# A change to a kernel

A Trainium2 kernel in raw Bass. Each change is traced through the code before it is run; then its result is given, and at the end why.

## The inputs

The reference program's inputs, by name, type and shape:

~~~text
dense_ctx: float32 [1024, 16]
ids: int32 [1024, 32]
tbl_0: float32 [125000, 32]
tbl_1: float32 [125000, 32]
tbl_2: float32 [125000, 32]
tbl_3: float32 [1250, 32]
tbl_4: float32 [1000, 32]
tbl_5: float32 [1000, 32]
tbl_6: float32 [1250, 32]
tbl_7: float32 [12500, 32]
tbl_8: float32 [1250, 32]
tbl_9: float32 [125000, 32]
tbl_10: float32 [1000, 32]
tbl_11: float32 [125000, 32]
tbl_12: float32 [1000, 32]
tbl_13: float32 [12500, 32]
tbl_14: float32 [1250, 32]
tbl_15: float32 [12500, 32]
tbl_16: float32 [12500, 32]
tbl_17: float32 [1250, 32]
tbl_18: float32 [1250, 32]
tbl_19: float32 [125000, 32]
tbl_20: float32 [125000, 32]
tbl_21: float32 [12500, 32]
tbl_22: float32 [12500, 32]
tbl_23: float32 [1250, 32]
tbl_24: float32 [1000, 32]
tbl_25: float32 [1000, 32]
tbl_26: float32 [12500, 32]
tbl_27: float32 [1250, 32]
tbl_28: float32 [1250, 32]
tbl_29: float32 [1000, 32]
tbl_30: float32 [1000, 32]
tbl_31: float32 [1250, 32]
W_top1: float32 [272, 512]
b_top1: float32 [512]
W_top2: float32 [512, 256]
b_top2: float32 [256]
W_top3: float32 [256, 1]
L0_rec_filter_0: float32 [1, 1024, 128]
L0_rec_filter_1: float32 [1, 4096, 128]
~~~

## The kernel

This version passes the check below.

~~~python
from contextlib import ExitStack
import concourse.bass as bass
from concourse import mybir
F32 = mybir.dt.float32
F32R = mybir.dt.float32r
BF16 = mybir.dt.bfloat16
I32 = mybir.dt.int32
U32 = mybir.dt.uint32
ALU = mybir.AluOpType
ACT = mybir.ActivationFunctionType
AX = mybir.AxisListType
P = 128
FIELDS = 32
DIM = 32
BATCH = 1024
N1 = 128
N2 = 128
COLS = 512
B_TILE = COLS // DIM
TILES = BATCH // B_TILE
BLOCKS = BATCH // P
T_BLOCK = TILES // BLOCKS
PARTS = 3
XROWS = PARTS * FIELDS
H_CHUNK = 4
M_CHUNK = P // H_CHUNK
GROUPS = FIELDS // H_CHUNK
MG = N1 // M_CHUNK
GCOLS = MG * COLS
SHIFTS = FIELDS // 2 // H_CHUNK
HALF = FIELDS // 2
KINDS = "PVPFPPFP"
LEAD = {"P": 5, "V": 5, "F": 2}
FULL = [g for g in range(GROUPS) if KINDS[g] == "F"]
SPLIT = [g for g in range(GROUPS) if KINDS[g] != "F"]
ON_POOL = [g for g in range(GROUPS) if KINDS[g] == "P"]
ON_DVE = [g for g in range(GROUPS) if KINDS[g] == "V"]
Z_RING = 3
HI_RING = 4
LO_RING = 3
MAKES = [[((s + LEAD[kind]) // GROUPS, g) for kind in "FVP" for g in range(GROUPS)
          if KINDS[g] == kind and (s + LEAD[kind]) % GROUPS == g] for s in range(GROUPS)]
ORDER = [made for step in MAKES for made in step]
AHEAD_OF = {g: ahead for ahead, g in ORDER}
FIRST = [g for ahead, g in ORDER if ahead]
LAST = [g for ahead, g in ORDER if not ahead]
assert [g for _, g in ORDER if g in SPLIT] == sorted(SPLIT, key=lambda g: (AHEAD_OF[g], g))
TOP1 = 512
TOP2 = 256
CTX = 16
def ring_slot(parity, g, size):
    return (len(SPLIT) * parity + SPLIT.index(g)) % size
def slot_before(parity, g, size):
    at = len(SPLIT) * parity + SPLIT.index(g)
    back = next(n for n in range(1, 2 * len(SPLIT) + 1) if (at - n) % (2 * len(SPLIT)) % size == at % size)
    r = SPLIT.index(g) - back
    return -(r // len(SPLIT)), SPLIT[r % len(SPLIT)]
def build_dlrm(nc, ctx_t, ids, tables, w_top1, b_top1, w_top2, b_top2, w_top3, filt0, filt0_t, filt1, selectors, out):
    es = ExitStack()
    with es:
        def sb(name, shape, dt):
            return es.enter_context(nc.sbuf_tensor(name, shape, dt))
        def sem(name):
            return es.enter_context(nc.semaphore(name))
        ids_sb = sb("ids_sb", [P, BLOCKS, FIELDS], I32)
        idx_now = sb("idx_now", [P, FIELDS], I32)
        emb = sb("emb", [P, FIELDS, DIM], F32)
        emb_t = sb("emb_t", [P, DIM, 32], F32)
        parts = sb("parts", [P, PARTS, 2, DIM, B_TILE], BF16)
        xs = sb("xs", [XROWS, 2 * T_BLOCK * COLS], BF16)
        sel = sb("sel", [XROWS, 14, P], BF16)
        rep = sb("rep", [P, COLS], F32)
        z1 = sb("z1", [P, MG, COLS], F32)
        z1_half = sb("z1_half", [3 * 32, COLS], F32)
        half_hl = sb("half_hl", [3 * 32, COLS], F32R)
        w0_lhh = sb("w0_lhh", [3 * 32, N1], F32R)
        w0 = sb("w0", [P, SHIFTS + 1, N1], F32)
        w1_hi = sb("w1_hi", [P, GROUPS, MG, N2], F32R)
        w1_lo = sb("w1_lo", [P, GROUPS, MG, N2], F32R)
        w1_full = sb("w1_full", [P, len(FULL), MG, N2], F32)
        prev = sb("prev", [P, 2, MG, COLS], F32)
        z = sb("z", [P, Z_RING + 1, GCOLS], F32)
        z_hi = sb("z_hi", [P, HI_RING, GCOLS], F32R)
        z_lo = sb("z_lo", [P, LO_RING, GCOLS], F32R)
        cur2 = sb("cur2", [P, DIM, B_TILE], F32)
        sums = sb("sums", [P, 2, BATCH], F32)
        bias1 = sb("bias1", [P, TOP1 // P], F32)
        bias2 = sb("bias2", [P, TOP2 // P], F32)
        w3 = sb("w3", [P, TOP2 // P], F32)
        w0_t = z[:, Z_RING, 0:(SHIFTS + 1) * N1].rearrange("p (s n) -> p s n", n=N1)
        t1_w = z[:, 0, 0:2 * TOP1].rearrange("p (k n) -> p k n", k=2)
        t1_wc = z[0:CTX, 0, 2 * TOP1:3 * TOP1]
        t2_w = z[:, 1, 0:4 * TOP2].rearrange("p (k n) -> p k n", k=4)
        ctx_sb = z[0:CTX, 1, 4 * TOP2:4 * TOP2 + BATCH]
        emb_tiles = emb_t[:].rearrange("p d (s b) -> p s d b", s=2)
        y = emb_t[0:1, :, :].rearrange("p d b -> p (d b)")
        ps = es.enter_context(nc.psum_tensor("ps", [P, 8, COLS], F32))
        X_BANK, S_BANK, ACC1, ACC2 = 0, 2, 4, 6
        ids_in = sem("ids_in")
        w0_in = sem("w0_in")
        w1_in = sem("w1_in")
        sel_in = sem("sel_in")
        small_in = sem("small_in")
        tower_in = sem("tower_in")
        idx_ready = sem("idx_ready")
        gathered = sem("gathered")
        emb_taken = sem("emb_taken")
        part_ready = sem("part_ready")
        rest_ready = sem("rest_ready")
        parts_ready = sem("parts_ready")
        xs_first = sem("xs_first")
        xs_ready = sem("xs_ready")
        sel_ready = sem("sel_ready")
        w0_ready = sem("w0_ready")
        w1_hi_ready = sem("w1_hi_ready")
        w1_lo_ready = sem("w1_lo_ready")
        s_ready = sem("s_ready")
        rep_ready = sem("rep_ready")
        z1_ready = sem("z1_ready")
        half_hi = sem("half_hi")
        half_lo = sem("half_lo")
        w0_hi = sem("w0_hi")
        w0_lo = sem("w0_lo")
        l1_done = sem("l1_done")
        relu1_done = sem("relu1_done")
        sum1_done = sem("sum1_done")
        turned = [sem(f"turned_{x}") for x in ("even", "odd")]
        x_ready = sem("x_ready")
        z_ready = sem("z_ready")
        hi_ready = sem("hi_ready")
        lo_pool = sem("lo_pool")
        lo_dve = sem("lo_dve")
        mm_done = sem("mm_done")
        acc2_free = sem("acc2_free")
        cur2_free = sem("cur2_free")
        t_mm = sem("t_mm")
        t_act = sem("t_act")
        y_out = sem("y_out")
        TURN_DMAS = 2 * (MG - 1)
        XS_DMAS = 4 * PARTS
        def spread_to(k):
            return 16 * XS_DMAS * k + 16 * (XS_DMAS - PARTS)
        def groups_to(t, g):
            return GROUPS * t + (g + 1)
        def made_to(t, g):
            if isinstance(t, int) and t == 0 and AHEAD_OF[g]:
                return FIRST.index(g) + 1
            if isinstance(t, int) and t == TILES - 1 and not AHEAD_OF[g]:
                return len(FIRST) + GROUPS * t + LAST.index(g) + 1
            return GROUPS * (t - AHEAD_OF[g]) + (len(FIRST) + ORDER.index((AHEAD_OF[g], g)) + 1)
        def rank(kind, t, g):
            return len(kind) * t + (kind.index(g) + 1)
        def z_slot(parity, g):
            return Z_RING if g in FULL else ring_slot(parity, g, Z_RING)
        def x_bank(t, g):
            order = FIRST.index(g) if isinstance(t, int) and t == 0 and AHEAD_OF[g] else (
                len(FIRST) + LAST.index(g) if isinstance(t, int) and t == TILES - 1 and not AHEAD_OF[g] else
                len(FIRST) + ORDER.index((AHEAD_OF[g], g)))
            return X_BANK + order % 2
        def reused(t, g, size):
            return not (isinstance(t, int) and slot_before(t % 2, g, size)[0] > t)
        def makes(t, parity, s):
            return [(t + ahead, g, parity ^ ahead) for ahead, g in MAKES[s]
                    if not (ahead and isinstance(t, int) and t == TILES - 1)]
        def at_start(t):
            return isinstance(t, int) and t == 0
        def every_tile(eng, tile):
            tile(0, 0, True)
            with eng.Fori(0, (TILES - 4) // 2) as i:
                tile(2 * i + 1, 1, True)
                tile(2 * i + 2, 0, True)
            tile(TILES - 3, 1, True)
            tile(TILES - 2, 0, False)
            tile(TILES - 1, 1, False)
        def every_tile_by_block(eng, tile):
            tile(0, 0, True)
            with eng.Fori(0, BLOCKS - 1) as k:
                tile(T_BLOCK * k + 1, 1, True)
                tile(T_BLOCK * k + 2, 0, True, k + 1)
                with eng.Fori(0, 3) as i:
                    tile(T_BLOCK * k + 2 * i + 3, 1, True)
                    tile(T_BLOCK * k + 2 * i + 4, 0, True)
            with eng.Fori(0, 2) as i:
                tile(TILES - T_BLOCK + 2 * i + 1, 1, True)
                tile(TILES - T_BLOCK + 2 * i + 2, 0, True)
            tile(TILES - 3, 1, True)
            tile(TILES - 2, 0, False)
            tile(TILES - 1, 1, False)
        block = es.enter_context(nc.Block())
        @block.sync
        def _(sp):
            sp.dma_start(ids_sb[:], ids.rearrange("(k p) f -> p k f", p=P)).then_inc(ids_in, 16)
            sp.dma_start(z[0:XROWS, 2, 0:14 * P], selectors).then_inc(sel_in, 16)
            sp.dma_start(w0[:], filt0).then_inc(w0_in, 16)
            sp.dma_start(w0_t, filt0_t).then_inc(w0_in, 16)
            sp.dma_start(z[:, 0:2, :], filt1.rearrange("p (r c) -> p r c", r=2)).then_inc(w1_in, 16)
            for n, g in enumerate(FULL):
                sp.dma_start(w1_full[:, n, :, :].rearrange("p m n -> p (m n)"),
                             filt1[:, g * MG * N2:(g + 1) * MG * N2]).then_inc(small_in, 16)
            with nc.allow_non_contiguous_dma(reason="a few hundred bias and weight elements"):
                sp.dma_start(bias1[:], b_top1.rearrange("(c p) -> p c", p=P)).then_inc(small_in, 16)
                sp.dma_start(bias2[:], b_top2.rearrange("(c p) -> p c", p=P)).then_inc(small_in, 16)
                sp.dma_start(w3[:], w_top3.rearrange("(c p) o -> p (c o)", p=P)).then_inc(small_in, 16)
            def value(x):
                return x if isinstance(x, int) else sp.snap(x)
            def spread_parts(k):
                ready = value(k + 1)
                places = [value((k % 2) * (T_BLOCK * COLS) + q * 2 * COLS) for q in range(4)]
                sp.wait_ge(parts_ready, ready)
                for q, at in enumerate(places):
                    for part in range(PARTS):
                        sp.dma_start(xs[part * FIELDS:(part + 1) * FIELDS, bass.ds(at, 2 * COLS)],
                                     parts[q * 32:(q + 1) * 32, part, :, :, :].rearrange("p s d b -> p (s d b)")
                                     ).then_inc(xs_first if isinstance(k, int) and q == 0 else xs_ready, 16)
            def turn_prev(t, parity):
                ready = value(t + 1)
                sp.wait_ge(relu1_done, ready)
                for turn in range(1, MG):
                    cut = P - turn * M_CHUNK
                    sp.dma_start(prev[0:cut, parity, turn, :],
                                 prev[turn * M_CHUNK:P, parity, 0, :]).then_inc(turned[parity], 16)
                    sp.dma_start(prev[cut:P, parity, turn, :],
                                 prev[0:turn * M_CHUNK, parity, 0, :]).then_inc(turned[parity], 16)
            spread_parts(0)
            turn_prev(0, 0)
            turn_prev(1, 1)
            def tile(t, parity, more, block=None):
                if not at_start(t) and not (isinstance(t, int) and t == TILES - 1):
                    turn_prev(t + 1, 1 - parity)
                if block is not None:
                    spread_parts(block)
            every_tile_by_block(sp, tile)
            for g in SPLIT[-3:-1]:
                if g in ON_POOL:
                    sp.wait_ge(lo_pool, rank(ON_POOL, TILES - 1, g))
                else:
                    sp.wait_ge(lo_dve, rank(ON_DVE, TILES - 1, g))
            sp.dma_start(t1_w, w_top1[0:2 * P, :].rearrange("(k p) n -> p k n", p=P)).then_inc(tower_in, 16)
            sp.dma_start(t1_wc, w_top1[2 * P:2 * P + CTX, :]).then_inc(tower_in, 16)
            sp.dma_start(ctx_sb, ctx_t).then_inc(tower_in, 16)
            sp.dma_start(t2_w, w_top2.rearrange("(k p) n -> p k n", p=P)).then_inc(tower_in, 16)
            sp.wait_ge(t_act, 14)
            sp.dma_start(out.rearrange("b o -> o b"), y).then_inc(y_out, 16)
            sp.wait_ge(y_out, 16)
        @block.gpsimd
        def _(pool):
            def gather(k, fields, idx):
                for f in fields:
                    nc.gpsimd.indirect_dma_start(
                        emb[:, f, :], None, tables[f],
                        bass.IndirectOffsetOnAxis(idx[:, f:f + 1].bitcast(U32), 0)).then_inc(gathered, 16)
            pool.wait_ge(ids_in, 16)
            gather(0, range(FIELDS), ids_sb[:, 0, :])
            nc.gpsimd.tensor_copy(idx_now[:], ids_sb[:, 1, :]).then_inc(idx_ready, 1)
            pool.wait_ge(idx_ready, 1)
            pool.wait_ge(emb_taken, 1)
            gather(1, range(29), idx_now)
            def low_part(t, g, parity):
                if g not in ON_POOL:
                    return
                pool.wait_ge(hi_ready, rank(SPLIT, t, g))
                back, used = slot_before(parity, g, LO_RING)
                if reused(t, g, LO_RING):
                    pool.wait_ge(mm_done, groups_to(t - back, used))
                nc.gpsimd.tensor_tensor(z_lo[:, ring_slot(parity, g, LO_RING), :], z[:, z_slot(parity, g), :],
                                        z_hi[:, ring_slot(parity, g, HI_RING), :].bitcast(F32),
                                        ALU.subtract).then_inc(lo_pool, 1)
            for g in FIRST:
                low_part(0, g, 0)
            def tile(t, parity, k=None, fields=()):
                left = list(fields)
                for s in range(GROUPS):
                    for made in makes(t, parity, s):
                        low_part(*made)
                        if left and made[1] in ON_POOL:
                            gather(k, [left.pop(0)], idx_now)
                if left:
                    gather(k, left, idx_now)
            shares = [5, 5, 5, 5, 5, 4, 3, 0]
            by_tile = [range(sum(shares[:n]), sum(shares[:n + 1])) for n in range(T_BLOCK)]
            def half_before(k):
                for n in range(2):
                    tile(T_BLOCK * k + n + 1, (n + 1) % 2, k + 1, by_tile[6 + n])
            def half_after(k, more):
                if more:
                    pool.wait_ge(gathered, 16 * FIELDS * (k + 2))
                    nc.gpsimd.tensor_copy(idx_now[:], ids_sb[:, bass.ds(k + 2, 1), :].rearrange(
                        "p o f -> p (o f)")).then_inc(idx_ready, 1)
                    pool.wait_ge(idx_ready, k + 2)
                    pool.wait_ge(emb_taken, k + 2)
                for n in range(6):
                    tile(T_BLOCK * k + n + 3, (n + 1) % 2, k + 2, by_tile[n] if more else ())
            tile(0, 0)
            with pool.Fori(0, BLOCKS - 2) as k:
                half_before(k)
                half_after(k, True)
            half_before(BLOCKS - 2)
            half_after(BLOCKS - 2, False)
            with pool.Fori(0, (T_BLOCK - 2) // 2) as i:
                tile(TILES - T_BLOCK + 2 * i + 1, 1)
                tile(TILES - T_BLOCK + 2 * i + 2, 0)
            tile(TILES - 1, 1)
        @block.scalar
        def _(act):
            act.wait_ge(sel_in, 16)
            nc.scalar.activation(sel[:].rearrange("p k n -> p (k n)"), z[0:XROWS, 2, 0:14 * P],
                                 ACT.Copy).then_inc(sel_ready, 1)
            act.wait_ge(w0_ready, 1)
            nc.scalar.activation(w0_lhh[:], w0[0:96, SHIFTS, :], ACT.Copy).then_inc(w0_hi, 1)
            act.wait_ge(w1_in, 16)
            nc.scalar.activation(w1_hi[:].rearrange("p (r g) m n -> p r (g m n)", r=2), z[:, 0:2, :],
                                 ACT.Copy).then_inc(w1_hi_ready, 1)
            act.wait_ge(w1_hi_ready, 1)
            act.sem_inc(acc2_free, 2)
            def take_rep(t, first=False):
                act.wait_ge(s_ready, 4 * t + 1)
                if not first:
                    act.wait_ge(z1_ready, 3 * t)
                nc.scalar.activation(rep[:], ps[:, S_BANK, :], ACT.Copy).then_inc(rep_ready, 1)
            def relu1(t, parity, first=False):
                act.wait_ge(l1_done, t + 1)
                if not first:
                    act.wait_ge(z_ready, made_to(t - 2, LAST[-1]))
                    act.wait_ge(turned[parity], 16 * TURN_DMAS * (t // 2))
                    act.wait_ge(sum1_done, t - 1)
                nc.scalar.activation(prev[:, parity, 0, :], ps[:, ACC1 + parity, :], ACT.Relu).then_inc(relu1_done, 1)
            def relu2(t, parity):
                act.wait_ge(mm_done, GROUPS * (t + 1))
                act.wait_ge(cur2_free, t + 1)
                nc.scalar.activation(cur2[:].rearrange("p d b -> p (d b)"), ps[:, ACC2 + parity, :],
                                     ACT.Relu).then_inc(acc2_free, 1)
            def high_part(t, g, parity):
                if g not in SPLIT:
                    return
                act.wait_ge(z_ready, made_to(t, g))
                back, used = slot_before(parity, g, HI_RING)
                if reused(t, g, HI_RING):
                    act.wait_ge(mm_done, groups_to(t - back, used))
                nc.scalar.activation(z_hi[:, ring_slot(parity, g, HI_RING), :], z[:, z_slot(parity, g), :],
                                     ACT.Copy).then_inc(hi_ready, 1)
            def high_half(t, first=False):
                act.wait_ge(z1_ready, 3 * t + 3)
                if not first:
                    act.wait_ge(l1_done, t)
                nc.scalar.activation(half_hl[:], z1_half[:], ACT.Copy).then_inc(half_hi, 1)
            def cast_part(k, part):
                if part == 0:
                    act.wait_ge(emb_taken, k + 1)
                    if not isinstance(k, int):
                        act.wait_ge(xs_ready, spread_to(k - 1))
                else:
                    act.wait_ge(rest_ready, 2 * k + part)
                nc.scalar.activation(parts[:, part, :, :, :], emb_tiles, ACT.Copy).then_inc(
                    parts_ready if part == PARTS - 1 else part_ready, 1)
            for part in range(PARTS):
                cast_part(0, part)
            for t in range(2):
                take_rep(t, t == 0)
                high_half(t, t == 0)
                relu1(t, t, True)
            for g in FIRST:
                high_part(0, g, 0)
            def tile(t, parity, more, block=None):
                for s in range(GROUPS):
                    if block is not None and s in (3, 5, 7):
                        cast_part(block, s // 2 - 1)
                    if s == 0 and not at_start(t) and not (isinstance(t, int) and t == TILES - 1):
                        relu1(t + 1, 1 - parity)
                    if more and s == 0:
                        take_rep(t + 2)
                    if s == 1 and not at_start(t):
                        relu2(t - 1, 1 - parity)
                    for made in makes(t, parity, s):
                        high_part(*made)
                    if more and s == 4:
                        high_half(t + 2)
            every_tile_by_block(act, tile)
            relu2(TILES - 1, 1)
            act.wait_ge(small_in, 16 * (3 + len(FULL)))
            act.wait_ge(mm_done, GROUPS * TILES)
            for half in range(2):
                for o in range(4):
                    act.wait_ge(t_mm, 4 * half + o + 1)
                    nc.scalar.activation(z[:, 2 + half, o * COLS:(o + 1) * COLS], ps[:, 4 * half + o, :],
                                         ACT.Relu, bias=bias1[:, o:o + 1]).then_inc(t_act, 1)
            for half in range(2):
                for o in range(2):
                    act.wait_ge(t_mm, 8 + 2 * half + o + 1)
                    nc.scalar.activation(z1[:, 2 * half + o, :], ps[:, 2 * half + o, :],
                                         ACT.Relu, bias=bias2[:, o:o + 1]).then_inc(t_act, 1)
            for half in range(2):
                act.wait_ge(t_mm, 12 + half + 1)
                nc.scalar.activation(y[0:1, half * COLS:(half + 1) * COLS], ps[0:1, 4 + half, :],
                                     ACT.Copy).then_inc(t_act, 1)
        @block.vector
        def _(dve):
            def take_emb(k):
                dve.wait_ge(gathered, 16 * FIELDS * (k + 1))
                if not isinstance(k, int):
                    dve.wait_ge(parts_ready, k)
                nc.vector.transpose(emb_t[:], emb[:].rearrange("p h d -> p d h")).then_inc(emb_taken, 1)
            def take_rest(k, part):
                dve.wait_ge(part_ready, 2 * k + part + 1)
                nc.vector.tensor_tensor(emb_tiles, emb_tiles, parts[:, part, :, :, :],
                                        ALU.subtract).then_inc(rest_ready, 1)
            def z1_part(t, n, first=False):
                dve.wait_ge(s_ready, 4 * t + 2 + n)
                if n == 0:
                    dve.wait_ge(rep_ready, t + 1)
                    if not first:
                        dve.wait_ge(l1_done, t)
                if n < 2:
                    nc.vector.tensor_tensor(z1[:, 2 * n:2 * n + 2, :], ps[:, S_BANK:S_BANK + 2, :],
                                            rep[:, None, :].to_broadcast([P, 2, COLS]), ALU.mult).then_inc(z1_ready, 1)
                else:
                    nc.vector.tensor_tensor(z1_half[:], ps[0:96, S_BANK, :], rep[0:96, :],
                                            ALU.mult).then_inc(z1_ready, 1)
            def sum1(t, parity):
                dve.wait_ge(relu1_done, t + 1)
                nc.vector.tensor_reduce(sums[:, 0, bass.ds(B_TILE * t, B_TILE)],
                                        prev[:, parity, 0, :].rearrange("p (d b) -> p b d", d=DIM),
                                        AX.X, ALU.add).then_inc(sum1_done, 1)
            def sum2(t):
                dve.wait_ge(acc2_free, t + 3)
                nc.vector.tensor_reduce(sums[:, 1, bass.ds(B_TILE * t, B_TILE)],
                                        cur2[:].rearrange("p d b -> p b d"), AX.X, ALU.add).then_inc(cur2_free, 1)
            def product(t, g, parity):
                dve.wait_ge(x_ready, made_to(t, g))
                if g == FIRST[0]:
                    dve.wait_ge(turned[parity], 16 * TURN_DMAS * (t // 2 + 1))
                if g in FULL:
                    n = FULL.index(g) - 1
                    if n >= 0 or not at_start(t):
                        dve.wait_ge(mm_done, groups_to(t, FULL[n]) if n >= 0 else groups_to(t - 1, FULL[n]))
                elif reused(t, g, Z_RING):
                    back, used = slot_before(parity, g, Z_RING)
                    if used in ON_POOL:
                        dve.wait_ge(lo_pool, rank(ON_POOL, t - back, used))
                    else:
                        dve.wait_ge(lo_dve, rank(ON_DVE, t - back, used))
                nc.vector.tensor_tensor(z[:, z_slot(parity, g), :].rearrange("p (m c) -> p m c", m=MG),
                                        ps[:, x_bank(t, g), None, :].to_broadcast([P, MG, COLS]),
                                        prev[:, parity, :, :], ALU.mult).then_inc(z_ready, 1)
            def low_part(t, g, parity):
                if g not in ON_DVE:
                    return
                dve.wait_ge(hi_ready, rank(SPLIT, t, g))
                back, used = slot_before(parity, g, LO_RING)
                if reused(t, g, LO_RING):
                    dve.wait_ge(mm_done, groups_to(t - back, used))
                nc.vector.tensor_tensor(z_lo[:, ring_slot(parity, g, LO_RING), :], z[:, z_slot(parity, g), :],
                                        z_hi[:, ring_slot(parity, g, HI_RING), :].bitcast(F32),
                                        ALU.subtract).then_inc(lo_dve, 1)
            def low_half(t):
                dve.wait_ge(half_hi, t + 1)
                nc.vector.tensor_tensor(half_hl[64:96, :], z1_half[64:96, :], half_hl[64:96, :].bitcast(F32),
                                        ALU.subtract).then_inc(half_lo, 1)
            nc.vector.memset(cur2[:], 0.0).then_inc(cur2_free, 1)
            dve.wait_ge(w0_in, 32)
            nc.vector.tensor_tensor(w0[:], w0[:], w0_t, ALU.add).then_inc(w0_ready, 1)
            dve.wait_ge(w0_hi, 1)
            nc.vector.tensor_tensor(w0_lhh[0:32, :], w0[0:32, SHIFTS, :], w0_lhh[0:32, :].bitcast(F32),
                                    ALU.subtract).then_inc(w0_lo, 1)
            dve.wait_ge(w1_hi_ready, 1)
            nc.vector.tensor_tensor(w1_lo[:].rearrange("p (r g) m n -> p r (g m n)", r=2), z[:, 0:2, :],
                                    w1_hi[:].rearrange("p (r g) m n -> p r (g m n)", r=2).bitcast(F32),
                                    ALU.subtract).then_inc(w1_lo_ready, 1)
            dve.wait_ge(w1_lo_ready, 1)
            dve.wait_ge(sel_ready, 1)
            take_emb(0)
            take_rest(0, 0)
            take_rest(0, 1)
            for t in range(2):
                for n in range(3):
                    z1_part(t, n, t == 0)
                low_half(t)
                if t == 0:
                    sum1(0, 0)
            def lows(pending, made):
                for one in pending:
                    low_part(*one)
                return [one for one in made if one[1] in ON_DVE]
            pending = []
            for g in FIRST:
                product(0, g, 0)
                pending = lows(pending, [(0, g, 0)])
            assert not pending
            def tile(t, parity, more, block=None):
                pending = []
                for s in range(GROUPS):
                    if block is not None and s == 2:
                        take_emb(block)
                    if block is not None and s in (4, 6):
                        take_rest(block, s // 2 - 2)
                    if more and 1 <= s <= 3:
                        z1_part(t + 2, s - 1)
                    if s == 2 and not (isinstance(t, int) and t == TILES - 1):
                        sum1(t + 1, 1 - parity)
                    if s == 4 and not at_start(t):
                        sum2(t - 1)
                    made = makes(t, parity, s)
                    for one in made:
                        product(*one)
                    if made:
                        pending = lows(pending, made)
                    if more and s == 6:
                        low_half(t + 2)
                lows(pending, [])
            every_tile_by_block(dve, tile)
            sum2(TILES - 1)
        @block.tensor
        def _(pe):
            def columns(t):
                return xs[:, bass.ds((t % (2 * T_BLOCK)) * COLS, COLS)]
            def spread(bank, form, t):
                return nc.tensor.matmul(ps[:, bank, :], sel[:, form, :], columns(t), start=True, stop=True)
            def l1_piece(t, n, first=False):
                if n == 0:
                    if isinstance(t, int) and t < 2:
                        pe.wait_ge(xs_first, 16 * PARTS)
                    else:
                        pe.wait_ge(xs_ready, spread_to(t // T_BLOCK))
                    if not first:
                        pe.wait_ge(z1_ready, 3 * t)
                    spread(S_BANK, GROUPS, t).then_inc(s_ready, 1)
                elif n == 1:
                    pe.wait_ge(rep_ready, t + 1)
                    spread(S_BANK, GROUPS + 1, t)
                    spread(S_BANK + 1, GROUPS + 2, t).then_inc(s_ready, 1)
                elif n == 2:
                    pe.wait_ge(z1_ready, 3 * t + 1)
                    spread(S_BANK, GROUPS + 3, t)
                    spread(S_BANK + 1, GROUPS + 4, t).then_inc(s_ready, 1)
                else:
                    pe.wait_ge(z1_ready, 3 * t + 2)
                    spread(S_BANK, GROUPS + 5, t).then_inc(s_ready, 1)
            def l1_matmuls(t, parity, n, first=False):
                if n == 0:
                    pe.wait_ge(z1_ready, 3 * t + 2)
                    if not first:
                        pe.wait_ge(relu1_done, t - 1)
                acc = ps[:, ACC1 + parity, :]
                for s in (2 * n, 2 * n + 1):
                    nc.tensor.matmul(acc, w0[:, s, :], z1[:, s, :], start=(s == 0), stop=False)
                if n == 1:
                    pe.wait_ge(half_lo, t + 1)
                    nc.tensor.matmul(acc, w0_lhh[:], half_hl[:], start=False, stop=True).then_inc(l1_done, 1)
            def x_form(t, g, first=False):
                if not first:
                    pe.wait_ge(z_ready, made_to(t, g) - 2)
                spread(x_bank(t, g), g, t).then_inc(x_ready, 1)
            def group(t, g, parity):
                acc = ps[:, ACC2 + parity, :]
                if g in FULL:
                    pe.wait_ge(z_ready, made_to(t, g))
                    for m in range(MG):
                        last = nc.tensor.matmul(acc, w1_full[:, FULL.index(g), m, :],
                                                z[:, Z_RING, m * COLS:(m + 1) * COLS],
                                                start=(g == 0 and m == 0), stop=(g == GROUPS - 1 and m == MG - 1))
                else:
                    hi = z_hi[:, ring_slot(parity, g, HI_RING), :]
                    lo = z_lo[:, ring_slot(parity, g, LO_RING), :]
                    pe.wait_ge(hi_ready, rank(SPLIT, t, g))
                    for m in range(MG):
                        c = slice(m * COLS, (m + 1) * COLS)
                        nc.tensor.matmul(acc, w1_lo[:, g, m, :], hi[:, c], start=(g == 0 and m == 0), stop=False)
                        nc.tensor.matmul(acc, w1_hi[:, g, m, :], hi[:, c], start=False, stop=False)
                    if g in ON_POOL:
                        pe.wait_ge(lo_pool, rank(ON_POOL, t, g))
                    else:
                        pe.wait_ge(lo_dve, rank(ON_DVE, t, g))
                    for m in range(MG):
                        c = slice(m * COLS, (m + 1) * COLS)
                        last = nc.tensor.matmul(acc, w1_hi[:, g, m, :], lo[:, c], start=False,
                                                stop=(g == GROUPS - 1 and m == MG - 1))
                last.then_inc(mm_done, 1)
            pe.wait_ge(sel_ready, 1)
            pe.wait_ge(w0_ready, 1)
            pe.wait_ge(w0_lo, 1)
            for t in range(2):
                for n in range(4):
                    l1_piece(t, n, t == 0)
                l1_matmuls(t, t, 0, True)
                l1_matmuls(t, t, 1, True)
            for n, g in enumerate(FIRST):
                x_form(0, g, n < 2)
            pe.wait_ge(w1_lo_ready, 1)
            pe.wait_ge(small_in, 16 * (3 + len(FULL)))
            def tile(t, parity, more):
                pe.wait_ge(acc2_free, t + 1)
                for g in range(GROUPS):
                    if more and g < 4:
                        l1_piece(t + 2, g)
                    for made in makes(t, parity, g):
                        x_form(made[0], made[1])
                    group(t, g, parity)
                    if more and g in (4, 7):
                        l1_matmuls(t + 2, parity, (g - 4) // 3)
            every_tile(pe, tile)
            pe.wait_ge(tower_in, 64)
            pe.wait_ge(z_ready, GROUPS * TILES)
            for half in range(2):
                c = slice(half * COLS, (half + 1) * COLS)
                pe.wait_ge(cur2_free, TILES - 31 if half == 0 else TILES + 1)
                for o in range(4):
                    n = slice(o * P, (o + 1) * P)
                    acc = ps[:, 4 * half + o, :]
                    nc.tensor.matmul(acc, t1_wc[:, n], ctx_sb[:, c], start=True, stop=False)
                    nc.tensor.matmul(acc, t1_w[:, 0, n], sums[:, 0, c], start=False, stop=False)
                    nc.tensor.matmul(acc, t1_w[:, 1, n], sums[:, 1, c], start=False, stop=True).then_inc(t_mm, 1)
            for half in range(2):
                pe.wait_ge(t_act, 4 * (half + 1))
                for o in range(2):
                    for k in range(4):
                        last = nc.tensor.matmul(ps[:, 2 * half + o, :], t2_w[:, k, o * P:(o + 1) * P],
                                                z[:, 2 + half, k * COLS:(k + 1) * COLS], start=(k == 0), stop=(k == 3))
                    last.then_inc(t_mm, 1)
            for half in range(2):
                pe.wait_ge(t_act, 8 + 2 * (half + 1))
                for k in range(2):
                    last = nc.tensor.matmul(ps[0:1, 4 + half, :], w3[:, k:k + 1], z1[:, 2 * half + k, :],
                                            start=(k == 0), stop=(k == 1))
                last.then_inc(t_mm, 1)
def selector_matrix():
    import numpy as np
    sel = np.zeros((PARTS, FIELDS, 14, P), np.float32)
    for row in range(P):
        j, low = row // 32, row % 32
        for g in range(GROUPS):
            sel[:, H_CHUNK * g + j, g, row] = 1.0
        sel[:, low, GROUPS, row] = 1.0
        for s in range(SHIFTS):
            sel[:, (low + H_CHUNK * s + j) % FIELDS, GROUPS + 1 + s, row] = 1.0
        sel[:, (low + HALF) % FIELDS, GROUPS + 1 + SHIFTS, row] = 1.0
    return sel.reshape(XROWS, 14 * P)
def kernel(**inputs):
    import numpy as np
    import concourse.bacc as bacc
    from concourse.bass_utils import run_bass_kernel_spmd
    a = {name: np.ascontiguousarray(x) for name, x in inputs.items()}
    tables = [a[f"tbl_{f}"] for f in range(FIELDS)]
    w = a["L0_rec_filter_0"].reshape(FIELDS, FIELDS, N1)
    filt0 = np.zeros((P, SHIFTS + 1, N1), np.float32)
    filt0_t = np.zeros((P, SHIFTS + 1, N1), np.float32)
    for s in range(HALF + 1):
        for h in range(FIELDS if s < HALF else HALF):
            for copy in ((s % H_CHUNK,) if s < HALF else range(3)):
                row, chunk = copy * FIELDS + h, s // H_CHUNK
                filt0[row, chunk] = w[h, (h + s) % FIELDS]
                if s:
                    filt0_t[row, chunk] = w[(h + s) % FIELDS, h]
    v = a["L0_rec_filter_1"].reshape(GROUPS, H_CHUNK, MG, M_CHUNK, N2)
    filt1 = np.ascontiguousarray(np.stack([np.stack(
        [v[:, j, (j + turn) % MG] for turn in range(MG)], 1) for j in range(H_CHUNK)]).transpose(0, 3, 1, 2, 4))
    filt1 = filt1.reshape(P, GROUPS * MG * N2)
    arrays = {
        "ctx_t": np.ascontiguousarray(a["dense_ctx"].T), "ids_in_dram": a["ids"],
        "w_top1": a["W_top1"], "b_top1": a["b_top1"], "w_top2": a["W_top2"], "b_top2": a["b_top2"],
        "w_top3": a["W_top3"], "filt0": filt0, "filt0_t": filt0_t, "filt1": filt1,
        "selectors": selector_matrix(),
    }
    for f in range(FIELDS):
        arrays[f"table_{f}"] = tables[f]
    nc = bacc.Bacc("TRN2", target_bir_lowering=False, num_devices=1)
    d = {n: nc.dram_tensor(n, x.shape, mybir.dt.from_np(x.dtype), kind="ExternalInput").ap() for n, x in arrays.items()}
    out = nc.dram_tensor("y_dram", (BATCH, 1), F32, kind="ExternalOutput").ap()
    build_dlrm(nc, d["ctx_t"], d["ids_in_dram"], [d[f"table_{f}"] for f in range(FIELDS)], d["w_top1"], d["b_top1"],
               d["w_top2"], d["b_top2"], d["w_top3"], d["filt0"], d["filt0_t"], d["filt1"], d["selectors"], out)
    r = run_bass_kernel_spmd(nc, [arrays], core_ids=[0])
    return r.results[0]["y_dram"]
~~~

## The check

Each version is built for the chip and then run in the instruction-level simulator with its race detector on. The run must end, and the outputs must be finite and agree with the reference within bounds. A version can fail by a data race, a semaphore race, a deadlock, NaN or inf, wrong values, a read of memory that it has not written, or a refusal by the build. The simulator fills memory that was never written with NaN and refuses most reads of bytes that still belong to an earlier tile.

## Change 1, to the kernel above

~~~diff
--- before.py
+++ after.py
@@ -29,7 +29,7 @@
 GCOLS = MG * COLS
 SHIFTS = FIELDS // 2 // H_CHUNK
 HALF = FIELDS // 2
-KINDS = "PVPFPPFP"
+KINDS = "VPPVPPFP"
 LEAD = {"P": 5, "V": 5, "F": 2}
 FULL = [g for g in range(GROUPS) if KINDS[g] == "F"]
 SPLIT = [g for g in range(GROUPS) if KINDS[g] != "F"]
~~~

### Trace

1. The diff has one hunk: KINDS goes from "PVPFPPFP" to "VPPVPPFP". Group 0 moves from Pool to DVE, group 1 from DVE to Pool, group 3 from full precision to DVE split. It touches FULL, SPLIT, ON_POOL, ON_DVE, MAKES, ORDER, FIRST, LAST, `w1_full`, the slots of z, z_hi and z_lo, the x banks, and the counts on z_ready, hi_ready, lo_pool, lo_dve and mm_done.

2. Derived lists: FULL=[6], SPLIT=[0,1,2,3,4,5,7], ON_POOL=[1,2,4,5,7], ON_DVE=[0,3]. MAKES by s: 0:(0,5); 1: none; 2:(0,7); 3:(1,0); 4:(0,6),(1,1); 5:(1,2); 6:(1,3); 7:(1,4). ORDER is 5,7,0,6,1,2,3,4; FIRST=[0,1,2,3,4]; LAST=[5,7,6]. The assert compares 5,7,0,1,2,3,4 with the same sorted list, so it holds.

3. Are the z_ready counts right? Five products come first, so made_to(0,5)=6 and made_to(1,0)=5+2+1=8. The last tile gives 5+504+3=512, equal to GROUPS*TILES. The x banks run 0,1,0,1,0, then 1 for order 5, and eight per tile keeps them alternating; `made_to(t, g) - 2` names the product that last read the bank.

4. Two tiles now use 14 ring positions, divisible by neither 3 nor 4. Does the wrap lose a predecessor? `slot_before` searches modulo 14. Size 3: position 0 finds 12, 1 finds 13, 2 finds 11, the rest go back three. Size 4: 0 finds 12, 1 finds 13, 2 finds 10, 3 finds 11. The predecessors are true ones; only the depth shrinks.

5. Does the shorter distance deadlock? Start: low_part(0,3) on DVE and high_part(0,4) on ACT wait for mm_done 1. PE reaches group(0,0) after x_form(0,5), which needs z_ready 4, and hi and lo of (0,0), all earlier. Pool's low (0,4) needs mm_done 2; PE's step 1 needs rep_ready 3, which ACT gives after mm_done 1. `assert not pending` holds, since group 4 is on Pool.

6. Middle, t odd: ACT's high (t+1,0) waits for mm(t,5), and (t+1,1) at s=4 for mm(t,7), with high_half behind it. PE needs half_lo only after group 7, and its x_forms need products DVE issues before stalling in low(t+1,0). At s=7 ACT's (t+1,4) and DVE's low(t+1,3) wait for mm(t+1,0), whose inputs are already issued. No cycle appears.

7. The full slot: `n = FULL.index(g) - 1` is -1 for group 6, so the product waits for mm(t-1,6), the slot's only earlier user. small_in reaches 16*4 on both sides. `w1_full` shrinks by 2048 bytes per partition.

8. The tail reuses z slots 0 and 1 for tower weights: `t1_w = z[:, 0, ...]`, `t2_w = z[:, 1, ...]`, `ctx_sb = z[0:CTX, 1, ...]`. SP's guard is `for g in SPLIT[-3:-1]`, still groups 4 and 5. Do these still own slots 0 and 1 in tile 63? Formerly positions 9 and 10 gave slots 0 and 1, with group 7 in slot 2. Now parity 1 gives 7+4=11, slot 2, for group 4; 12, slot 0, for group 5; 13, slot 1, for group 7.

9. SP therefore waits for lo_pool 5*63+3=318 and then 319, whereas group 7's low part is 320. Could anything else order product(63,7), its high part and its low part before the DMAs into slot 1? SP's other late wait, turn_prev's relu1_done, precedes these. Product(63,7) waits only for x_ready and the low of position 10, group 3. After 319 SP issues `t2_w` and `ctx_sb`, while Pool's low(63,7), at least, still has to read slot 1. Reaching 319 means only that low(63,5) is done.

10. The columns overlap: t2_w covers 0 to 1023 and ctx_sb covers 1024 to 2047 of slot 1, and z(63,7) fills all 2048. PE's later `tower_in` wait orders only PE's reads.

11. Forecast: no build fault or deadlock was found. The first failure should be unordered access to z slot 1, between the tower DMAs and group 7 of the last tile; wrong values would only follow from it. The missing ordering holds on every schedule.

Verdict before the run: it fails with a data race (chance of passing: 3 in 100).

### Result

The version failed with a data race.

~~~text
RaceCondition: Single-core race (core 0)
WRITE(z) without proper synchronization with prior op READ(z) which is Pool instruction #588, but this WRITE is only synchronized with Pool instructions through #587. The current op is SDMA packets on HWDGE queue of SP (qSPDynamicHW) engines 0,1,2,3,4,5,6,7,8,9,10,11,12,13,14,15 (#491 on engine 0).
Prior Instruction I-1180 :  PL TensorTensor wait:S[mm_done]>=508 out=[dt.float32r@z_lo_set+2048:[[6144, 128], [1, 2048]]] in=[dt.float32@z_set+2048:[[8192, 128], [1, 2048]], dt.float32@z_hi_set+2048:[[8192, 128], [1, 2048]]] op=AluOpType.subtract  update:S[lo_pool]++1
Current Instruction I-280 :  SP DMACopy out=[dt.float32@z_set+3072:[[8192, 16], [1, 1024]]] in=[dt.float32@ctx_t_set:[[1024, 16], [1, 1024]]] queue=qSPDynamicHW mode=Copy oob_is_err=True cce_op=AluOpType.bypass single_packet=False ant_dge_precooked=True  update:S[tower_in]+=16
~~~

## Trying a fix

Steps 8 and 9 found it: Pool #588, I-1180, is low(63,7), its `mm_done` 508 being group 3 of tile 63; the write at z+3072 is `ctx_sb`. SP must wait for the last users of slots 0 and 1, groups 5 and 7.

~~~diff
--- before.py
+++ after.py
@@ -231,5 +231,5 @@
                     spread_parts(block)
             every_tile_by_block(sp, tile)
-            for g in SPLIT[-3:-1]:
+            for g in SPLIT[-2:]:
                 if g in ON_POOL:
                     sp.wait_ge(lo_pool, rank(ON_POOL, TILES - 1, g))
~~~

SPLIT[-2:] gives groups 5 and 7, so SP waits for lo_pool 319 and 320 before all four tower DMAs. Each low part follows its product and high part, which covers every access to the two slots. Count 320 is Pool's last, and no low part waits for tower_in, so no cycle arises. Slot 2, group 4's, is rewritten only after mm_done 512. The remaining risk is a tail fault or wrong values hidden until now. Chance of passing: 93 in 100.

The patched version passed the check.

The pass confirms that `SPLIT[-2:]` orders the tower DMAs after both slots' last readers, and that no tail fault followed; the patched version was not run on a chip. It cures the fault and keeps all of change 1. It gives up one overlap: the slot 0 loads, `t1_w` and `t1_wc`, also wait for group 7, though group 5 would do. The slice and the slot numbers stay fixed by hand.

## Why change 1 failed

The rule, from the code, is that a slot may be refilled only by a write that is ordered after its last reader. In the passing kernel, six split groups give positions 9, 10 and 11 in tile 63, so groups 4, 5 and 7 end in slots 0, 1 and 2, and the wait on `SPLIT[-3:-1]` frees slots 0 and 1.

Results on a chip could be wrong too: nothing in the code keeps the DMA behind the read, so group 7 could use tower data.

The trace in hindsight. The forecast was right, and the deciding steps 8 and 9 hold.

Step 4 is false in "only the depth shrinks". The distance falls to two at positions 0 and 1, but for size 3 position 2 goes back five to 11, and for size 4 positions 2 and 3 go back six, to 10 and 11. The predecessors listed there are right.

Step 6 is too broad in "its x_forms need products DVE issues before stalling in low(t+1,0)". That holds through PE's step 6, but x_form(t+1,4) at step 7 waits for product(t+1,2), which DVE issues after that stall; mm(t,5) ends the stall first, so there is still no cycle. Step 7's "only earlier user" leaves out `w0_t`, which lies in the same slot at the start and which DVE itself reads before its first product.

The patched version ran to the end with the changed KINDS, so the deadlock doubts of steps 5 and 6 are settled for the simulated run.

To carry over. When a change alters how many items share a ring, recompute which item last holds each slot, and check that any later reuse of a hand-numbered slot is ordered, directly or through other waits, after that item's last reader.
